# Start-up work redistributed over queues and engines, and the last pair's final layer computed in two halves

A Trainium2 kernel in raw Bass, reviewed for correctness before it was run.

## The reference

~~~python
import numpy as np
import jax
import jax.numpy as jnp
def _softmax(x, axis=-1):
    return jax.nn.softmax(x, axis=axis)
def _gelu(x):
    return jax.nn.gelu(x, approximate=True)
def _silu(x):
    return jax.nn.silu(x)
def _sigmoid(x):
    return jax.nn.sigmoid(x)
def _layernorm(x, axis=-1, eps=1e-5):
    m = jnp.mean(x, axis=axis, keepdims=True)
    v = jnp.var(x, axis=axis, keepdims=True)
    return (x - m) / jnp.sqrt(v + eps)
def _scatter_add(tgt, idx, src, axis=0):
    return tgt.at[idx].add(src)
def _segment_sum(src, seg, n):
    return jax.ops.segment_sum(src, seg, n)
kernel_name = 'mk_rec_standalone_d1_rec_6c5955'
def setup_inputs(seed: int = 0):
    np.random.seed(seed)
    _w = jnp.asarray
    def _rec_inputs():
        import jax
        import jax.numpy as jnp
        _rk = jax.random.key(seed)
        r_x = -0.000611745 + 1.00059 * jax.random.normal(jax.random.fold_in(_rk, 1), (1024, 39, 16), jnp.float32)
        return r_x
    r_x = _rec_inputs()
    def _L0_rec_setup():
        import jax, jax.numpy as jnp
        import numpy as np
        F0 = 39
        CIN_SIZES = [128, 128, 128]
        B, D = (4096, 16)
        def _cin_forward(x, weights, biases):
            x0 = x
            xk = x
            fields = [F0] + CIN_SIZES
            outs = []
            for idx, s in enumerate(CIN_SIZES):
                fk = fields[idx]
                w = weights[idx].reshape(F0, fk, s)
                out = jnp.einsum('bid,bjd,ijs->bsd', x0, xk, w) + biases[idx][None, :, None]
                outs.append(out)
                xk = out
            res = jnp.concatenate(outs[1:], axis=1)
            return jnp.sum(res, axis=-1)
        key = jax.random.key(seed)
        ks = jax.random.split(key, 7)
        fields = [F0] + CIN_SIZES
        inp = {'x': jax.random.normal(ks[0], (B, F0, D), dtype=jnp.float32)}
        for i, s in enumerate(CIN_SIZES):
            m = fields[i] * F0
            inp[f'w{i}'] = jax.random.normal(ks[1 + 2 * i], (m, s), dtype=jnp.float32) * (2.0 / (m + s)) ** 0.5
            inp[f'b{i}'] = jax.random.normal(ks[2 + 2 * i], (s,), dtype=jnp.float32) * 0.02
        return inp
    _L0_rec_all = _L0_rec_setup()
    _L0_rec_in = {k: v for k, v in _L0_rec_all.items() if k in ('w0', 'b0', 'w1', 'b1', 'w2', 'b2', )}
    del _L0_rec_all
    return {
        "r_x": r_x,
        "L0_rec_w0": _L0_rec_in["w0"],
        "L0_rec_b0": _L0_rec_in["b0"],
        "L0_rec_w1": _L0_rec_in["w1"],
        "L0_rec_b1": _L0_rec_in["b1"],
        "L0_rec_w2": _L0_rec_in["w2"],
        "L0_rec_b2": _L0_rec_in["b2"],
    }
def reference(r_x, L0_rec_w0, L0_rec_b0, L0_rec_w1, L0_rec_b1, L0_rec_w2, L0_rec_b2):
    import jax
    import jax.numpy as jnp
    def _L0_rec_ref(x, w0, b0, w1, b1, w2, b2):
        import jax, jax.numpy as jnp
        import numpy as np
        F0 = 39
        CIN_SIZES = [128, 128, 128]
        B, D = (4096, 16)
        def _cin_forward(x, weights, biases):
            x0 = x
            xk = x
            fields = [F0] + CIN_SIZES
            outs = []
            for idx, s in enumerate(CIN_SIZES):
                fk = fields[idx]
                w = weights[idx].reshape(F0, fk, s)
                out = jnp.einsum('bid,bjd,ijs->bsd', x0, xk, w) + biases[idx][None, :, None]
                outs.append(out)
                xk = out
            res = jnp.concatenate(outs[1:], axis=1)
            return jnp.sum(res, axis=-1)
        return _cin_forward(x, [w0, w1, w2], [b0, b1, b2])
    y = _L0_rec_ref(r_x, L0_rec_w0, L0_rec_b0, L0_rec_w1, L0_rec_b1, L0_rec_w2, L0_rec_b2)
    return y
_drawn_inputs = setup_inputs
def setup_inputs(seed=0):
    import zlib
    import numpy as np
    out = dict(_drawn_inputs(seed))
    spreads = {}
    factors = {'L0_rec_b0': 3.951}
    for name, (base, spread) in spreads.items():
        noise = np.random.default_rng([zlib.crc32(name.encode()), seed]).standard_normal(out[name].shape)
        drawn = base * np.exp(spread * noise) if base else spread * noise
        out[name] = jnp.asarray(drawn.astype(out[name].dtype))
    for name, factor in factors.items():
        out[name] = (out[name] * factor).astype(out[name].dtype)
    return out
~~~

## The kernel before

This version passed the check below.

~~~python
import concourse.bass as bass
from concourse import mybir
from contextlib import ExitStack
B, F, D, S = 1024, 39, 16, 128
N = B * D
CH = 1024
NCH = N // CH
HB = 512
CB = CH // D
REP = 128 // F
R3 = REP * F
SHIFTS = (F + 1) // 2
NT = -(-SHIFTS // REP)
NG = CH // 128
GB = 128 // D
FX = F + 1
PB = 2 * CB
PAIRS = NCH // 2
LOW_LAG = 2
LEAD = 4
ZR, ZHR, ZLR, XR = 5, 6, 6, 2
def rows_of(t):
    return min(REP, SHIFTS - REP * t) * F
AFTER = dict(zip((20, 22, 24, 26, 28, 30, 32), range(NT)))
SEQ = [u for i in range(F) for u in [("o1", i)] + ([("o0", AFTER[i])] if i in AFTER else [])]
U = len(SEQ)
FIELD = [SEQ.index(("o1", i)) for i in range(F)]
TILE = [SEQ.index(("o0", t)) for t in range(NT)]
ALL = range(U)
DVE_LOW = FIELD[0::3]
POOL_LOW = [k for k in FIELD if k not in DVE_LOW]
def ring(size, units):
    n = len(units)
    short = next(k for k in range(n) if (n - k * (size - 1)) % size == 0)
    long = (n - short * (size - 1)) // size
    return dict(zip(units, (s for run in [size] * long + [size - 1] * short for s in range(run))))
ZS, ZHS, ZLS = ring(ZR, ALL), ring(ZHR, FIELD), ring(ZLR, FIELD)
def present(c):
    return TILE if isinstance(c, int) and c < 0 else FIELD if isinstance(c, int) and c == NCH - 1 else list(ALL)
def count(c, k, among=ALL):
    before_first = len([u for u in TILE if u in among])
    rank = len([u for u in present(c) if u in among and u <= k])
    return rank if isinstance(c, int) and c < 0 else before_first + c * len(among) + rank
def holder(slots, c, k):
    held = [u for u in present(c) if u < k and slots.get(u) == slots[k]]
    if held:
        return c, held[-1]
    if isinstance(c, int) and c < 0:
        return None
    held = [u for u in present(c - 1) if slots.get(u) == slots[k]]
    return (c - 1, held[-1]) if held else None
PE_TURN = {1: 0, 2: 1}
PE_G = {4 + g: g for g in range(NG)}
PE_LAYER2 = {12 + n: range(6 * n, min(6 * n + 6, F)) for n in range(7)}
ACT_O1 = 2
ACT_TURN = {5: 0, 6: 1}
ACT_G = {8 + g: g for g in range(NG)}
ACT_Y2 = 22
ACT_X3 = {17: 0, 21: 1}
ACT_O0 = 36
DVE_X3 = {19: 0, 23: 1}
def cin_kernel(nc: bass.Bass, xr, xt, w0, b0, w1, b1, w2, b2, out):
    f32, f32r, bf16 = mybir.dt.float32, mybir.dt.float32r, mybir.dt.bfloat16
    ALU, ACT = mybir.AluOpType, mybir.ActivationFunctionType
    ctx = ExitStack()
    with ctx:
        def sb(name, shape, dt=f32):
            return ctx.enter_context(nc.sbuf_tensor(name, shape, dt))
        def sem(name):
            return ctx.enter_context(nc.semaphore(name))
        w1h = sb("w1h", [128, F, S], f32r)
        w1l = sb("w1l", [128, F, S], f32r)
        w2s = sb("w2s", [128, F, S])
        w0s = sb("w0s", [R3, NT, S])
        bias = sb("bias", [128, 3])
        b2x = sb("b2x", [128, 1])
        pick = sb("pick", [R3, F, S], bf16)
        one_hot = sb("one_hot", [R3, F])
        minus = sb("minus", [R3, 2])
        ident = sb("ident", [128, 128])
        ones = sb("ones", [128, NG])
        xa = sb("xa", [R3, CH])
        xs = sb("xs", [R3, XR, CH])
        x3 = sb("x3", [R3, 2, CH], bf16)
        o0 = sb("o0", [128, 2, CH])
        z = sb("z", [128, ZR, CH])
        zh = sb("zh", [128, ZHR, CH], f32r)
        zl = sb("zl", [128, ZLR, CH], f32r)
        o1 = sb("o1", [128, CH])
        o1t = sb("o1t", [128, NG, 128])
        rest = o1[0:R3, :]
        part = o1t[0:R3, 0:NG // 2, :].rearrange("p g j -> p (g j)").bitcast(bf16)
        xd = sb("xd", [128, NG, GB, FX])
        gs = sb("gs", [128, FX, PB])
        y2 = sb("y2", [128, PB])
        w1raw = gs[:, 0:F, 0:S]
        w0b = o0[0:R3, 1, 0:NT * S].rearrange("p (t s) -> p t s", t=NT)
        xb_p = [ctx.enter_context(nc.psum_tensor(f"xb{i}", [128, CH], f32)) for i in range(2)]
        o1_p = ctx.enter_context(nc.psum_tensor("o1_p", [128, CH], f32))
        misc = ctx.enter_context(nc.psum_tensor("misc", [128, 2, HB], f32))
        w1_in = [sem(f"w1_in{q}") for q in range(3)]
        w2_in, w0_in, bias_in = sem("w2_in"), sem("w0_in"), sem("bias_in")
        ones_in, xa_in, xd_in = sem("ones_in"), sem("xa_in"), sem("xd_in")
        xs_in = [sem(f"xs_in{k}") for k in range(XR)]
        zeroed, consts, picks, ones_set = sem("zeroed"), sem("consts"), sem("picks"), sem("ones_set")
        w0_ready, w1h_ready, w1l_ready, b2_ready = sem("w0_ready"), sem("w1h_ready"), sem("w1l_ready"), sem("b2_ready")
        part_ready, rest_ready, x3_ready = sem("part_ready"), sem("rest_ready"), sem("x3_ready")
        o0_ready = sem("o0_ready")
        xb_ready, z_ready, zh_ready = sem("xb_ready"), sem("z_ready"), sem("zh_ready")
        low_dve, low_pool, unit_used = sem("low_dve"), sem("low_pool"), sem("unit_used")
        half_summed, o1_ready, turned, o1t_ready = sem("half_summed"), sem("o1_ready"), sem("turned"), sem("o1t_ready")
        gs_free = sem("gs_free")
        g_summed, g_ready, y2_summed, y2_ready = sem("g_summed"), sem("g_ready"), sem("y2_summed"), sem("y2_ready")
        stored = sem("stored")
        def chunks(eng, chunk):
            chunk(0, 0, None)
            with eng.Fori(0, PAIRS - 1) as p:
                chunk(2 * p + 1, 1, p)
                chunk(2 * p + 2, 0, p)
            chunk(NCH - 1, 1, PAIRS - 1)
        def await_unit(eng, sem_, unit, among=ALL):
            if unit is not None:
                eng.wait_ge(sem_, count(*unit, among))
        def await_low(eng, unit):
            if unit is not None:
                on_dve = unit[1] in DVE_LOW
                await_unit(eng, low_dve if on_dve else low_pool, unit, DVE_LOW if on_dve else POOL_LOW)
        def first(c):
            return isinstance(c, int) and c == 0
        def last(c):
            return isinstance(c, int) and c == NCH - 1
        def make_low(eng, c, k, done):
            await_unit(eng, zh_ready, (c, k), FIELD)
            await_unit(eng, unit_used, holder(ZLS, c, k))
            eng.tensor_tensor(zl[:, ZLS[k], :], z[:, ZS[k], :], zh[:, ZHS[k], :].bitcast(f32),
                              ALU.subtract).then_inc(done, 1)
        block = ctx.enter_context(nc.Block())
        @block.sync
        def _(sp):
            def load_xa(c):
                if not first(c):
                    await_unit(sp, z_ready, (c - 2, TILE[-1]))
                for r in range(REP):
                    sp.dma_start(xa[F * r:F * r + F, :], xr[0:F, bass.ds(c * CH, CH)]).then_inc(xa_in, 16)
            def load_shifts(c, tiles):
                for t in tiles:
                    user = (c - 1, TILE[t - XR]) if t >= XR else \
                        None if first(c) else (c - 2, TILE[max(u for u in range(NT) if u % XR == t)])
                    await_unit(sp, z_ready, user)
                    for r in range(rows_of(t) // F):
                        k = REP * t + r
                        sp.dma_start(xs[F * r:F * r + F, t % XR, :], xr[k:k + F, bass.ds(c * CH, CH)])\
                          .then_inc(xs_in[t % XR], 16)
            def load_diagonal(c):
                if not first(c):
                    sp.wait_ge(g_summed, c * NG)
                src = xt[bass.ds(c * CH, CH), :].rearrange("(g b d) f -> b d g f", g=NG, b=GB)
                for b in range(GB):
                    sp.dma_start(xd[D * b:D * b + D, :, b, 0:F], src[b]).then_inc(xd_in, 16)
            def store(pair):
                sp.wait_ge(g_ready, (pair + 1) * 2 * NG)
                sp.dma_start(out[0:S, bass.ds(pair * PB, PB)], gs[:, F, :]).then_inc(stored, 16)
                sp.wait_ge(y2_ready, pair + 1)
                sp.dma_start(out[S:2 * S, bass.ds(pair * PB, PB)], y2[:, :]).then_inc(stored, 16)
                sp.wait_ge(stored, (pair + 1) * 32)
                sp.sem_inc(gs_free, 1)
            def step(c):
                if not last(c):
                    load_xa(c + 1)
                    load_shifts(c + 1, range(XR))
                load_diagonal(c)
                if not last(c):
                    load_shifts(c + 1, range(XR, NT))
            load_xa(0)
            load_shifts(0, range(XR))
            for q in range(3):
                sp.dma_start(w1raw[:, 13 * q:13 * q + 13, :],
                             w1[13 * 128 * q:13 * 128 * (q + 1), :].rearrange("(i j) s -> j i s", j=128))\
                  .then_inc(w1_in[q], 16)
            load_shifts(0, range(XR, NT))
            sp.wait_ge(ones_set, 2)
            with nc.allow_non_contiguous_dma(reason="single ones, once"):
                for b in range(GB):
                    sp.dma_start(xd[D * b:D * b + D, :, b, F:FX], ones[0:D, :]).then_inc(ones_in, 16)
            step(0)
            with sp.Fori(0, PAIRS - 1) as p:
                step(2 * p + 1)
                step(2 * p + 2)
                store(p)
            step(NCH - 1)
            store(PAIRS - 1)
            sp.wait_ge(stored, NCH * 16)
        @block.gpsimd
        def _(pool):
            pool.memset(w0b, 0.0).then_inc(zeroed, 1)
            pool.memset(ones[:, :], 1.0).then_inc(ones_set, 1)
            pool.memset(xd[:, :, :, :], 0.0).then_inc(ones_set, 1)
            pool.memset(ident[:, :], 0.0).then_inc(consts, 1)
            pool.memset(one_hot[:, :], 0.0).then_inc(consts, 1)
            pool.memset(minus[:, :], -1.0).then_inc(consts, 1)
            pool.wait_ge(consts, 3)
            for r in range(REP):
                pool.affine_select(out=one_hot[:, :], in_=one_hot[:, :], compare_op=ALU.not_equal, fill=1.0,
                                   base=-F * r, pattern=[[-1, F]], channel_multiplier=1).then_inc(consts, 1)
                pool.wait_ge(consts, 4 + r)
            for r in range(2):
                pool.affine_select(out=minus[:, r:r + 1], in_=minus[:, r:r + 1], compare_op=ALU.is_ge, fill=0.0,
                                   base=-F * (r + 1), pattern=[[0, 1]], channel_multiplier=1).then_inc(consts, 1)
            pool.affine_select(out=ident[:, :], in_=ident[:, :], compare_op=ALU.not_equal, fill=1.0,
                               base=0, pattern=[[-1, 128]], channel_multiplier=1).then_inc(consts, 1)
            def chunk(c, par, pair):
                for k in POOL_LOW:
                    make_low(pool, c, k, low_pool)
            chunks(pool, chunk)
        @block.scalar
        def _(act):
            act.wait_ge(zeroed, 1)
            for w, dst in ((w0[0], w0s), (w0[1], w0b)):
                for r in range(REP):
                    k = r if r or dst is w0s else REP
                    act.dma_start(dst[F * r:F * r + F, k // REP:k // REP + len(range(k, SHIFTS, REP)), :],
                                  w[:, k:SHIFTS:REP, :]).then_inc(w0_in, 16)
            with nc.allow_non_contiguous_dma(reason="short bias columns"):
                for k, b in enumerate((b0, b1, b2)):
                    act.dma_start(bias[:, k:k + 1], b.rearrange("(s a) -> s a", a=1)).then_inc(bias_in, 16)
            act.dma_start(w2s[:, :, :], w2.rearrange("(i j) s -> j i s", j=128)).then_inc(w2_in, 16)
            def take_part(c, k):
                if k == 0:
                    act.wait_ge(xa_in, (c + 1) * 16 * REP)
                    act.activation(part, xa[:, :], ACT.Copy).then_inc(part_ready, 1)
                else:
                    act.wait_ge(rest_ready, c + 1)
                    act.activation(part, rest, ACT.Copy).then_inc(part_ready, 1)
            def finish_o0(c, par):
                await_unit(act, unit_used, (c - 1, TILE[-1]))
                for h in range(2):
                    act.activation(o0[:, par, h * HB:(h + 1) * HB], misc[:, h, :], ACT.Identity,
                                   bias=bias[:, 0:1]).then_inc(o0_ready, 1)
            def finish_o1(c):
                for h in range(2):
                    if h == 0:
                        act.wait_ge(half_summed, c + 1)
                    else:
                        await_unit(act, unit_used, (c, FIELD[-1]))
                    act.activation(o1[:, h * HB:(h + 1) * HB], o1_p[:, h * HB:(h + 1) * HB], ACT.Identity,
                                   bias=bias[:, 1:2]).then_inc(o1_ready, 1)
            def copy_turned(c, h):
                act.wait_ge(turned, 2 * c + h + 1)
                act.activation(o1t[:, 4 * h:4 * h + 4, :].rearrange("p g j -> p (g j)"), misc[:, h, :],
                               ACT.Copy).then_inc(o1t_ready, 1)
            def copy_g(c, par, pair, g):
                if g == 0 and par == 0:
                    act.wait_ge(gs_free, pair + 1)
                act.wait_ge(g_summed, c * NG + g + 1)
                at = par * CB + g * GB
                act.activation(gs[:, :, at:at + GB], misc[:, g % 2, 0:GB * FX].rearrange("p (b f) -> p f b", b=GB),
                               ACT.Copy).then_inc(g_ready, 1)
            def finish_y2(pair):
                act.wait_ge(y2_summed, pair + 1)
                act.activation(y2[:, :], misc[:, 0, 0:PB], ACT.Identity, bias=b2x[:, 0:1]).then_inc(y2_ready, 1)
            def chunk(c, par, pair):
                for i, k in enumerate(FIELD):
                    await_unit(act, z_ready, (c, k))
                    await_unit(act, unit_used, holder(ZHS, c, k))
                    act.activation(zh[:, ZHS[k], :], z[:, ZS[k], :], ACT.Copy).then_inc(zh_ready, 1)
                    if not first(c):
                        if i == ACT_O1:
                            finish_o1(c - 1)
                        if i in ACT_TURN:
                            copy_turned(c - 1, ACT_TURN[i])
                        if i in ACT_G:
                            copy_g(c - 1, 1 - par, pair, ACT_G[i])
                        if i == ACT_Y2 and par == 0:
                            finish_y2(pair)
                    if not last(c):
                        if i in ACT_X3:
                            take_part(c + 1, ACT_X3[i])
                        if i == ACT_O0:
                            finish_o0(c + 1, 1 - par)
            take_part(0, 0)
            take_part(0, 1)
            for q in range(3):
                act.wait_ge(w1_in[q], 16)
                act.activation(w1h[:, 13 * q:13 * q + 13, :], w1raw[:, 13 * q:13 * q + 13, :], ACT.Copy)\
                   .then_inc(w1h_ready, 1)
                if q == 0:
                    act.wait_ge(bias_in, 48)
                    finish_o0(0, 0)
            chunks(act, chunk)
            finish_o1(NCH - 1)
            for h in range(2):
                copy_turned(NCH - 1, h)
            for g in range(NG):
                copy_g(NCH - 1, 1, PAIRS - 1, g)
            finish_y2(PAIRS - 1)
        @block.vector
        def _(dve):
            def make_rest(c):
                if first(c):
                    dve.wait_ge(consts, 4 + REP + 1)
                dve.wait_ge(part_ready, 2 * c + 1)
                dve.scalar_tensor_tensor(out=rest, in0=part, scalar=minus[:, 0:1], in1=xa[:, :],
                                         op0=ALU.mult, op1=ALU.add).then_inc(rest_ready, 1)
            def make_x3(c, par):
                dve.wait_ge(part_ready, 2 * c + 2)
                dve.scalar_tensor_tensor(out=x3[:, par, :], in0=part, scalar=minus[:, 1:2], in1=rest,
                                         op0=ALU.mult, op1=ALU.add).then_inc(x3_ready, 1)
            def make_pairs(c, k):
                t = SEQ[k][1]
                p = rows_of(t)
                held = [u for u in range(NT) if u % XR == t % XR]
                loads = [16 * (rows_of(u) // F) for u in held]
                dve.wait_ge(xs_in[t % XR], (c + 1) * sum(loads) + sum(loads[:held.index(t) + 1]))
                if t == 0:
                    dve.wait_ge(xa_in, (c + 2) * 16 * REP)
                dve.tensor_tensor(z[0:p, ZS[k], :], xs[0:p, t % XR, :], xa[0:p, :], ALU.mult).then_inc(z_ready, 1)
            def make_product(c, par, k):
                i = SEQ[k][1]
                dve.wait_ge(xb_ready, c * F + i + 1)
                if i == 0:
                    dve.wait_ge(o0_ready, 2 * c + 2)
                dve.tensor_tensor(z[:, ZS[k], :], xb_p[(i + par) % 2][:, :], o0[:, par, :], ALU.mult)\
                   .then_inc(z_ready, 1)
            def chunk(c, par, pair):
                now = present(c)
                for n, k in enumerate(now + [None] * LOW_LAG):
                    if k is not None:
                        user = holder(ZS, c, k)
                        if user and user[1] in TILE:
                            await_unit(dve, unit_used, user)
                        elif user:
                            await_unit(dve, zh_ready, user, FIELD)
                            await_low(dve, user)
                        make_product(c, par, k) if SEQ[k][0] == "o1" else make_pairs(c, k)
                    if n >= LOW_LAG and now[n - LOW_LAG] in DVE_LOW:
                        make_low(dve, c, now[n - LOW_LAG], low_dve)
                    if k is not None and SEQ[k][0] == "o1" and SEQ[k][1] in DVE_X3 and not last(c):
                        if DVE_X3[SEQ[k][1]] == 0:
                            make_rest(c + 1)
                        else:
                            make_x3(c + 1, 1 - par)
            make_rest(0)
            make_x3(0, 0)
            dve.wait_ge(w0_in, 16 * 2 * REP)
            ends = [(0, NT - 1, R3), (NT - 1, NT, rows_of(NT - 1))]
            for a, b, p in ends:
                dve.tensor_tensor(w0s[0:p, a:b, :], w0s[0:p, a:b, :], w0b[0:p, a:b, :], ALU.add).then_inc(w0_ready, 1)
            chunk(-1, 1, None)
            dve.wait_ge(consts, 4 + REP)
            dve.tensor_copy(pick[:, :, :], one_hot[:, :].unsqueeze(2).broadcast_to([R3, F, S])).then_inc(picks, 1)
            dve.wait_ge(bias_in, 48)
            dve.tensor_scalar(b2x[:, :], bias[:, 2:3], float(D), None, ALU.mult).then_inc(b2_ready, 1)
            for q in range(3):
                dve.wait_ge(w1h_ready, q + 1)
                dve.tensor_tensor(w1l[:, 13 * q:13 * q + 13, :], w1raw[:, 13 * q:13 * q + 13, :],
                                  w1h[:, 13 * q:13 * q + 13, :].bitcast(f32), ALU.subtract).then_inc(w1l_ready, 1)
            dve.wait_ge(w1l_ready, 3)
            dve.sem_inc(gs_free, 1)
            chunks(dve, chunk)
        @block.tensor
        def _(pe):
            def spread(c, par, i):
                if i == 0:
                    pe.wait_ge(x3_ready, c + 1)
                user = (c, FIELD[i - 2]) if i >= 2 else None if first(c) else (c - 1, FIELD[i - 2])
                await_unit(pe, z_ready, user)
                for h in range(2):
                    mm = pe.matmul(xb_p[(i + par) % 2][:, h * HB:(h + 1) * HB], pick[:, i, :],
                                   x3[:, par, h * HB:(h + 1) * HB], start=True, stop=True)
                mm.then_inc(xb_ready, 1)
            def layer1(c, i):
                k, start, stop = FIELD[i], i == 0, i == F - 1
                acc = [o1_p[:, h * HB:(h + 1) * HB] for h in range(2)]
                at = [slice(h * HB, (h + 1) * HB) for h in range(2)]
                if first(c) and i % 13 == 0:
                    pe.wait_ge(w1l_ready, i // 13 + 1)
                await_unit(pe, zh_ready, (c, k), FIELD)
                def high(h):
                    if start and not first(c):
                        pe.wait_ge(o1_ready, 2 * c - 1 + h)
                    pe.matmul(acc[h], w1h[:, i, :], zh[:, ZHS[k], at[h]], start=start, stop=False)
                    pe.matmul(acc[h], w1l[:, i, :], zh[:, ZHS[k], at[h]], start=False, stop=False)
                def low(h):
                    return pe.matmul(acc[h], w1h[:, i, :], zl[:, ZLS[k], at[h]], start=False, stop=stop)
                high(0)
                if stop:
                    await_low(pe, (c, k))
                    low(0).then_inc(half_summed, 1)
                    high(1)
                else:
                    high(1)
                    await_low(pe, (c, k))
                    low(0)
                low(1).then_inc(unit_used, 1)
            def layer0(c, par, pair, t):
                p, k = rows_of(t), TILE[t]
                await_unit(pe, z_ready, (c, k))
                if t == 0 and pair is not None:
                    if par == 0:
                        pe.wait_ge(y2_ready, pair + 1)
                    pe.wait_ge(g_ready, c * NG)
                for h in range(2):
                    mm = pe.matmul(misc[:, h, :], w0s[0:p, t, :], z[0:p, ZS[k], h * HB:(h + 1) * HB],
                                   start=(t == 0), stop=(t == NT - 1))
                mm.then_inc(unit_used, 1)
            def turn(c, h):
                pe.wait_ge(o1_ready, 2 * c + h + 1)
                if h == 0 and not last(c):
                    pe.wait_ge(o0_ready, 2 * c + 4)
                for g in range(4):
                    k = (4 * h + g) * 128
                    mm = pe.transpose(misc[:, h, g * 128:(g + 1) * 128], o1[:, k:k + 128], ident[:, :])
                mm.then_inc(turned, 1)
            def g_sum(c, g):
                if g == 0:
                    pe.wait_ge(o1t_ready, 2 * c + 2)
                    pe.wait_ge(xd_in, (c + 1) * 16 * GB)
                if g >= 2:
                    pe.wait_ge(g_ready, c * NG + g - 1)
                pe.matmul(misc[:, g % 2, 0:GB * FX], o1t[:, g, :], xd[:, g, :, :].rearrange("p b f -> p (b f)"),
                          start=True, stop=True).then_inc(g_summed, 1)
            def layer2(c, fields):
                if fields[0] == 0:
                    pe.wait_ge(g_ready, (c + 1) * NG)
                for i in fields:
                    mm = pe.matmul(misc[:, 0, 0:PB], w2s[:, i, :], gs[:, i, :], start=(i == 0), stop=(i == F - 1))
                if fields[-1] == F - 1:
                    mm.then_inc(y2_summed, 1)
            def chunk(c, par, pair):
                now = present(c)
                for n, k in enumerate(now):
                    before_first = isinstance(c, int) and c < 0
                    if n + LEAD < len(now) and SEQ[now[n + LEAD]][0] == "o1":
                        spread(c, par, SEQ[now[n + LEAD]][1])
                    elif n + LEAD >= len(now) and not last(c) and not before_first:
                        spread(c + 1, 1 - par, n + LEAD - len(now))
                    what, i = SEQ[k]
                    if what == "o0":
                        layer0(c, par, pair, i)
                        continue
                    layer1(c, i)
                    if not first(c):
                        if i in PE_TURN:
                            turn(c - 1, PE_TURN[i])
                        if i in PE_G:
                            g_sum(c - 1, PE_G[i])
                        if par == 0 and i in PE_LAYER2:
                            layer2(c - 1, PE_LAYER2[i])
            pe.wait_ge(w0_ready, 2)
            chunk(-1, 1, None)
            pe.wait_ge(picks, 1)
            for i in range(LEAD):
                spread(0, 0, i)
            pe.wait_ge(consts, 4 + REP + 2)
            pe.wait_ge(ones_in, 16 * GB)
            pe.wait_ge(w2_in, 16)
            chunks(pe, chunk)
            for h in range(2):
                turn(NCH - 1, h)
            for g in range(NG):
                g_sum(NCH - 1, g)
            layer2(NCH - 1, range(F))
def kernel(**inputs):
    import numpy as np
    import concourse.bacc as bacc
    from concourse.bass_utils import run_bass_kernel_spmd
    x = np.asarray(inputs["r_x"])
    by_field = np.ascontiguousarray(x.transpose(1, 0, 2).reshape(F, N))
    arrays = {
        "xr": np.concatenate([by_field, by_field[:SHIFTS]]),
        "xt": np.ascontiguousarray(x.transpose(0, 2, 1).reshape(N, F)),
    }
    w = np.asarray(inputs["L0_rec_w0"]).reshape(F, F, S)
    at, to = np.arange(F)[:, None], (np.arange(F)[:, None] + np.arange(SHIFTS)) % F
    arrays["w0"] = np.stack([w[at, to], w[to, at]])
    arrays["b0"] = np.ascontiguousarray(inputs["L0_rec_b0"])
    for k in (1, 2):
        arrays[f"w{k}"] = np.ascontiguousarray(inputs[f"L0_rec_w{k}"])
        arrays[f"b{k}"] = np.ascontiguousarray(inputs[f"L0_rec_b{k}"])
    nc = bacc.Bacc("TRN2", target_bir_lowering=False, num_devices=1)
    ap = {n: nc.dram_tensor(n, a.shape, mybir.dt.float32, kind="ExternalInput").ap() for n, a in arrays.items()}
    out = nc.dram_tensor("out", (2 * S, B), mybir.dt.float32, kind="ExternalOutput").ap()
    cin_kernel(nc, ap["xr"], ap["xt"], ap["w0"], ap["b0"], ap["w1"], ap["b1"], ap["w2"], ap["b2"], out)
    got = run_bass_kernel_spmd(nc, [arrays], core_ids=[0])
    return np.ascontiguousarray(got.results[0]["out"].T)
~~~

## The change

The change shortens the head and the tail of the kernel. At the start, `w1` is loaded from the scalar queue while biases and `w2` go to the sync queue. GpSimd builds `pick` and two thirds of the low weights `w1l`, and the sync engine releases `gs` once all three parts are done. At the end, the last pair's `layer2` is split by columns: the half belonging to chunk 14 runs inside chunk 15, so only 64 columns remain after the loop.

~~~diff
--- before.py
+++ after.py
@@ -102,9 +102,10 @@
         w2_in, w0_in, bias_in = sem("w2_in"), sem("w0_in"), sem("bias_in")
         ones_in, xa_in, xd_in = sem("ones_in"), sem("xa_in"), sem("xd_in")
         xs_in = [sem(f"xs_in{k}") for k in range(XR)]
         zeroed, consts, picks, ones_set = sem("zeroed"), sem("consts"), sem("picks"), sem("ones_set")
-        w0_ready, w1h_ready, w1l_ready, b2_ready = sem("w0_ready"), sem("w1h_ready"), sem("w1l_ready"), sem("b2_ready")
+        w0_ready, w1h_ready, b2_ready = sem("w0_ready"), sem("w1h_ready"), sem("b2_ready")
+        w1l_ready = [sem(f"w1l_ready{q}") for q in range(3)]
         part_ready, rest_ready, x3_ready = sem("part_ready"), sem("rest_ready"), sem("x3_ready")
         o0_ready = sem("o0_ready")
         xb_ready, z_ready, zh_ready = sem("xb_ready"), sem("z_ready"), sem("zh_ready")
         low_dve, low_pool, unit_used = sem("low_dve"), sem("low_pool"), sem("unit_used")
@@ -133,8 +134,12 @@
             await_unit(eng, zh_ready, (c, k), FIELD)
             await_unit(eng, unit_used, holder(ZLS, c, k))
             eng.tensor_tensor(zl[:, ZLS[k], :], z[:, ZS[k], :], zh[:, ZHS[k], :].bitcast(f32),
                               ALU.subtract).then_inc(done, 1)
+        def low_weights(eng, q):
+            eng.wait_ge(w1h_ready, q + 1)
+            eng.tensor_tensor(w1l[:, 13 * q:13 * q + 13, :], w1raw[:, 13 * q:13 * q + 13, :],
+                              w1h[:, 13 * q:13 * q + 13, :].bitcast(f32), ALU.subtract).then_inc(w1l_ready[q], 1)
         block = ctx.enter_context(nc.Block())
         @block.sync
         def _(sp):
             def load_xa(c):
@@ -156,12 +161,12 @@
                     sp.wait_ge(g_summed, c * NG)
                 src = xt[bass.ds(c * CH, CH), :].rearrange("(g b d) f -> b d g f", g=NG, b=GB)
                 for b in range(GB):
                     sp.dma_start(xd[D * b:D * b + D, :, b, 0:F], src[b]).then_inc(xd_in, 16)
-            def store(pair):
+            def store(pair, sums):
                 sp.wait_ge(g_ready, (pair + 1) * 2 * NG)
                 sp.dma_start(out[0:S, bass.ds(pair * PB, PB)], gs[:, F, :]).then_inc(stored, 16)
-                sp.wait_ge(y2_ready, pair + 1)
+                sp.wait_ge(y2_ready, sums)
                 sp.dma_start(out[S:2 * S, bass.ds(pair * PB, PB)], y2[:, :]).then_inc(stored, 16)
                 sp.wait_ge(stored, (pair + 1) * 32)
                 sp.sem_inc(gs_free, 1)
             def step(c):
@@ -172,24 +177,27 @@
                 if not last(c):
                     load_shifts(c + 1, range(XR, NT))
             load_xa(0)
             load_shifts(0, range(XR))
-            for q in range(3):
-                sp.dma_start(w1raw[:, 13 * q:13 * q + 13, :],
-                             w1[13 * 128 * q:13 * 128 * (q + 1), :].rearrange("(i j) s -> j i s", j=128))\
-                  .then_inc(w1_in[q], 16)
+            with nc.allow_non_contiguous_dma(reason="short bias columns"):
+                for k, b in enumerate((b0, b1, b2)):
+                    sp.dma_start(bias[:, k:k + 1], b.rearrange("(s a) -> s a", a=1)).then_inc(bias_in, 16)
             load_shifts(0, range(XR, NT))
             sp.wait_ge(ones_set, 2)
             with nc.allow_non_contiguous_dma(reason="single ones, once"):
                 for b in range(GB):
                     sp.dma_start(xd[D * b:D * b + D, :, b, F:FX], ones[0:D, :]).then_inc(ones_in, 16)
+            sp.dma_start(w2s[:, :, :], w2.rearrange("(i j) s -> j i s", j=128)).then_inc(w2_in, 16)
+            for q in range(3):
+                sp.wait_ge(w1l_ready[q], 1)
+            sp.sem_inc(gs_free, 1)
             step(0)
             with sp.Fori(0, PAIRS - 1) as p:
                 step(2 * p + 1)
                 step(2 * p + 2)
-                store(p)
+                store(p, p + 1)
             step(NCH - 1)
-            store(PAIRS - 1)
+            store(PAIRS - 1, PAIRS + 1)
             sp.wait_ge(stored, NCH * 16)
         @block.gpsimd
         def _(pool):
             pool.memset(w0b, 0.0).then_inc(zeroed, 1)
@@ -207,8 +215,12 @@
                 pool.affine_select(out=minus[:, r:r + 1], in_=minus[:, r:r + 1], compare_op=ALU.is_ge, fill=0.0,
                                    base=-F * (r + 1), pattern=[[0, 1]], channel_multiplier=1).then_inc(consts, 1)
             pool.affine_select(out=ident[:, :], in_=ident[:, :], compare_op=ALU.not_equal, fill=1.0,
                                base=0, pattern=[[-1, 128]], channel_multiplier=1).then_inc(consts, 1)
+            pool.wait_ge(consts, 4 + REP)
+            pool.tensor_copy(pick[:, :, :], one_hot[:, :].unsqueeze(2).broadcast_to([R3, F, S])).then_inc(picks, 1)
+            for q in (1, 2):
+                low_weights(pool, q)
             def chunk(c, par, pair):
                 for k in POOL_LOW:
                     make_low(pool, c, k, low_pool)
             chunks(pool, chunk)
@@ -219,12 +231,12 @@
                 for r in range(REP):
                     k = r if r or dst is w0s else REP
                     act.dma_start(dst[F * r:F * r + F, k // REP:k // REP + len(range(k, SHIFTS, REP)), :],
                                   w[:, k:SHIFTS:REP, :]).then_inc(w0_in, 16)
-            with nc.allow_non_contiguous_dma(reason="short bias columns"):
-                for k, b in enumerate((b0, b1, b2)):
-                    act.dma_start(bias[:, k:k + 1], b.rearrange("(s a) -> s a", a=1)).then_inc(bias_in, 16)
-            act.dma_start(w2s[:, :, :], w2.rearrange("(i j) s -> j i s", j=128)).then_inc(w2_in, 16)
+            for q in range(3):
+                act.dma_start(w1raw[:, 13 * q:13 * q + 13, :],
+                              w1[13 * 128 * q:13 * 128 * (q + 1), :].rearrange("(i j) s -> j i s", j=128))\
+                   .then_inc(w1_in[q], 16)
             def take_part(c, k):
                 if k == 0:
                     act.wait_ge(xa_in, (c + 1) * 16 * REP)
                     act.activation(part, xa[:, :], ACT.Copy).then_inc(part_ready, 1)
@@ -254,11 +266,11 @@
                 act.wait_ge(g_summed, c * NG + g + 1)
                 at = par * CB + g * GB
                 act.activation(gs[:, :, at:at + GB], misc[:, g % 2, 0:GB * FX].rearrange("p (b f) -> p f b", b=GB),
                                ACT.Copy).then_inc(g_ready, 1)
-            def finish_y2(pair):
-                act.wait_ge(y2_summed, pair + 1)
-                act.activation(y2[:, :], misc[:, 0, 0:PB], ACT.Identity, bias=b2x[:, 0:1]).then_inc(y2_ready, 1)
+            def finish_y2(n, a=0, b=PB):
+                act.wait_ge(y2_summed, n + 1)
+                act.activation(y2[:, a:b], misc[:, 0, 0:b - a], ACT.Identity, bias=b2x[:, 0:1]).then_inc(y2_ready, 1)
             def chunk(c, par, pair):
                 for i, k in enumerate(FIELD):
                     await_unit(act, z_ready, (c, k))
                     await_unit(act, unit_used, holder(ZHS, c, k))
@@ -271,8 +283,10 @@
                         if i in ACT_G:
                             copy_g(c - 1, 1 - par, pair, ACT_G[i])
                         if i == ACT_Y2 and par == 0:
                             finish_y2(pair)
+                        if i == ACT_Y2 and last(c):
+                            finish_y2(pair, 0, CB)
                     if not last(c):
                         if i in ACT_X3:
                             take_part(c + 1, ACT_X3[i])
                         if i == ACT_O0:
@@ -282,18 +296,17 @@
             for q in range(3):
                 act.wait_ge(w1_in[q], 16)
                 act.activation(w1h[:, 13 * q:13 * q + 13, :], w1raw[:, 13 * q:13 * q + 13, :], ACT.Copy)\
                    .then_inc(w1h_ready, 1)
-                if q == 0:
-                    act.wait_ge(bias_in, 48)
-                    finish_o0(0, 0)
+            act.wait_ge(bias_in, 48)
+            finish_o0(0, 0)
             chunks(act, chunk)
             finish_o1(NCH - 1)
             for h in range(2):
                 copy_turned(NCH - 1, h)
             for g in range(NG):
                 copy_g(NCH - 1, 1, PAIRS - 1, g)
-            finish_y2(PAIRS - 1)
+            finish_y2(PAIRS, CB, PB)
         @block.vector
         def _(dve):
             def make_rest(c):
                 if first(c):
@@ -345,18 +358,11 @@
             ends = [(0, NT - 1, R3), (NT - 1, NT, rows_of(NT - 1))]
             for a, b, p in ends:
                 dve.tensor_tensor(w0s[0:p, a:b, :], w0s[0:p, a:b, :], w0b[0:p, a:b, :], ALU.add).then_inc(w0_ready, 1)
             chunk(-1, 1, None)
-            dve.wait_ge(consts, 4 + REP)
-            dve.tensor_copy(pick[:, :, :], one_hot[:, :].unsqueeze(2).broadcast_to([R3, F, S])).then_inc(picks, 1)
+            low_weights(dve, 0)
             dve.wait_ge(bias_in, 48)
             dve.tensor_scalar(b2x[:, :], bias[:, 2:3], float(D), None, ALU.mult).then_inc(b2_ready, 1)
-            for q in range(3):
-                dve.wait_ge(w1h_ready, q + 1)
-                dve.tensor_tensor(w1l[:, 13 * q:13 * q + 13, :], w1raw[:, 13 * q:13 * q + 13, :],
-                                  w1h[:, 13 * q:13 * q + 13, :].bitcast(f32), ALU.subtract).then_inc(w1l_ready, 1)
-            dve.wait_ge(w1l_ready, 3)
-            dve.sem_inc(gs_free, 1)
             chunks(dve, chunk)
         @block.tensor
         def _(pe):
             def spread(c, par, i):
@@ -372,9 +378,9 @@
                 k, start, stop = FIELD[i], i == 0, i == F - 1
                 acc = [o1_p[:, h * HB:(h + 1) * HB] for h in range(2)]
                 at = [slice(h * HB, (h + 1) * HB) for h in range(2)]
                 if first(c) and i % 13 == 0:
-                    pe.wait_ge(w1l_ready, i // 13 + 1)
+                    pe.wait_ge(w1l_ready[i // 13], 1)
                 await_unit(pe, zh_ready, (c, k), FIELD)
                 def high(h):
                     if start and not first(c):
                         pe.wait_ge(o1_ready, 2 * c - 1 + h)
@@ -418,13 +424,13 @@
                 if g >= 2:
                     pe.wait_ge(g_ready, c * NG + g - 1)
                 pe.matmul(misc[:, g % 2, 0:GB * FX], o1t[:, g, :], xd[:, g, :, :].rearrange("p b f -> p (b f)"),
                           start=True, stop=True).then_inc(g_summed, 1)
-            def layer2(c, fields):
+            def layer2(c, fields, a=0, b=PB):
                 if fields[0] == 0:
                     pe.wait_ge(g_ready, (c + 1) * NG)
                 for i in fields:
-                    mm = pe.matmul(misc[:, 0, 0:PB], w2s[:, i, :], gs[:, i, :], start=(i == 0), stop=(i == F - 1))
+                    mm = pe.matmul(misc[:, 0, 0:b - a], w2s[:, i, :], gs[:, i, a:b], start=(i == 0), stop=(i == F - 1))
                 if fields[-1] == F - 1:
                     mm.then_inc(y2_summed, 1)
             def chunk(c, par, pair):
                 now = present(c)
@@ -445,8 +451,10 @@
                         if i in PE_G:
                             g_sum(c - 1, PE_G[i])
                         if par == 0 and i in PE_LAYER2:
                             layer2(c - 1, PE_LAYER2[i])
+                        if last(c) and i in PE_LAYER2:
+                            layer2(c - 1, PE_LAYER2[i], 0, CB)
             pe.wait_ge(w0_ready, 2)
             chunk(-1, 1, None)
             pe.wait_ge(picks, 1)
             for i in range(LEAD):
@@ -458,9 +466,9 @@
             for h in range(2):
                 turn(NCH - 1, h)
             for g in range(NG):
                 g_sum(NCH - 1, g)
-            layer2(NCH - 1, range(F))
+            layer2(NCH - 1, range(F), CB, PB)
 def kernel(**inputs):
     import numpy as np
     import concourse.bacc as bacc
     from concourse.bass_utils import run_bass_kernel_spmd
~~~

## The check

The check is the build for the chip, then a run in the instruction-level simulator with its race detector on. The run must end, and the outputs must be finite and agree with the reference within bounds. The ways it can end:

A. it passes
B. a data race: two accesses to the same memory (SBUF, PSUM or DRAM) that nothing orders, a PSUM bank conflict among them
C. a semaphore race: a wait that different increments can meet, or an increment or clear that is not ordered with a wait and can change what the wait sees
D. deadlock or hang: instructions wait on each other for ever, whether the build finds the cycle, the simulator stops, or the run times out
E. NaN or inf turns up in an output or on the way
F. wrong values: finite, but they differ from the reference by more than the check allows
G. a read of memory that was never written or still holds another tile's data, or an access out of bounds
H. the build refuses the kernel: no space, an operand or instruction that the hardware rules do not allow, or a check of the builder such as low-precision accumulation
I. the chip stops the program with an error

## The review, before the run

**`w1raw` over `gs` (highest risk).**
- `w1raw` is `gs[:, 0:F, 0:S]`. Its readers are ACT (`w1h`), DVE (part 0) and GpSimd (parts 1 and 2).
- The first overwrite is `copy_g(0, 0, 0, 0)`, behind `act.wait_ge(gs_free, pair + 1)`.
- SP does `sp.wait_ge(w1l_ready[q], 1)` for all three parts, then `sp.sem_inc(gs_free, 1)`, so every read comes first.
- Each part has its own semaphore, so DVE and GpSimd increments cannot stand in for each other. PE waits on `w1l_ready[i // 13]` at i = 0, 13, 26.
- `w1h` reaches PE transitively, because `low_weights` first waits on `w1h_ready`.

**Start-up deadlock.**
- SP now blocks before `step(0)`. By then it has issued `xa`, all shifts, biases, ones and `w2`.
- The `w1l` parts need ACT's `w1h`, which needs `w1_in` (ACT queue), `xa_in` and `rest_ready`. DVE also needs the chunk 0 shifts and `w0_in`. None depends on `step(0)`.
- `load_shifts(0, range(XR, NT))` waits for DVE tiles of chunk -1, which run before `low_weights(dve, 0)`.
- `finish_o0(0, 0)` now follows all three `w1h` copies. It needs `unit_used` 7 from PE's chunk -1, which does not wait for it.

**`pick` on GpSimd.**
- `consts` is 6 after the three `one_hot` selects, and the copy waits for 7. PE waits on `picks`.
- The cast from f32 to bf16 with a zero-step source uses only SBUF.
- GpSimd already writes f32r through `tensor_tensor` in `make_low`, so `low_weights` there is no new operand form.

**`b2x`.** No engine waits on `b2_ready`. The write precedes chunk 0's products in DVE order, and ACT waits on `z_ready` from those. The old version relied on the same order.

**Counts at the tail.**
- Chunks 2, 4, …, 14 give seven `y2_summed`. Chunk 15 gives the eighth and the final `layer2` the ninth.
- `finish_y2(pair, 0, CB)` with pair 7 waits for 8; `finish_y2(PAIRS, CB, PB)` waits for 9.
- `store(PAIRS - 1, PAIRS + 1)` waits for `y2_ready` 9, so both halves are written. Looped stores still wait for `p + 1`.
- `gs_free` reaches 1 + 7 = 8, which is what chunk 15's `copy_g` asks for. Inside the loop `last(c)` is false because `c` is not an int.

**`y2` reuse.** Pair 6's store reads `y2`. SP raises `gs_free` to 8 only after `stored` 224. ACT waits for that at i = 8 of chunk 15, before writing `y2[:, 0:64]` at i = 22.

**`misc` bank 0 (least trusted place).**
- In chunk 15, PE's `layer2` at i = 12 waits for `g_ready` 15·8 = 120, so all eight copies for chunk 14 have left both banks.
- The group stays open from i = 12 to 18. `turn` ends at i = 2 and `g_sum` at i = 11, and chunk 15 has no tile units, so no other start touches the bank.
- `finish_y2` then reads it. The next PE write is `turn(15, 0)`, which has no `y2_ready` wait.
- It waits for `o1_ready` 31. ACT issues that after `finish_y2` on its in-order queue, so the read is done. The old tail ordered the reads of `copy_g(14, 6)` and `copy_g(14, 7)` by ACT's order too.

**Waiting cycle in chunk 15.**
- PE at i = 12 needs ACT to pass i = 15. Field 15 needs `spread(15)`, issued at n = 11, z from unit 10's slot, and `zh` from field 9's slot; all are available.
- ACT at i = 22 needs PE through i = 18. Low 18 comes after product 20 on DVE, whose spread was issued at n = 16.
- `store(6)` needs nothing from chunk 15.

**Columns.** Chunk 14 fills `gs` columns 0–63 and chunk 15 fills 64–127, matching the slices of `gs` and `y2`. `misc[:, 0, 0:64]` serves both. Numerics are unchanged.

**Other checks.** `bias_in` still totals 48, and `w2_in` 16 is issued before SP blocks. No SBUF or PSUM is added.

A 0.92, B 0.02, C 0.01, D 0.02, E 0.003, F 0.01, G 0.005, H 0.01, I 0.002

Forecast: A.

## The result

The version passed the check.

## Why

The change passed, so every trace below agrees with the run. The slips named with each are not run.

**`gs`, which also holds `w1raw`.** The raw weights lie in `gs[:, 0:F, 0:S]`, and `copy_g(0, 0, 0, 0)` is the first to write over them. ACT stops there at `act.wait_ge(gs_free, pair + 1)`. SP gives that first count only after `sp.wait_ge(w1l_ready[q], 1)` for all three parts. The parts now come from DVE (part 0) and GpSimd (parts 1 and 2), and each part has its own semaphore. With the former single counter, a GpSimd part could have met PE's wait for part 0: two engines' increments would have answered one wait.

**The start of SP.** SP now stops before `step(0)`. The three parts need `w1_in` (issued by ACT), `xa_in`, the chunk 0 shifts, `w0_in` and `w1h_ready`. All of these are issued before that stop or on another queue. `w2_in`, which PE awaits before its chunks, is also issued first. Had the three waits been put above `load_shifts(0, range(XR, NT))`, DVE's chunk -1 would have lacked its later shifts. `low_weights(dve, 0)`, which follows it in DVE order, would never have run.

**The counts of the split sum.** The loop runs `PAIRS - 1` = 7 trips and adds seven to `y2_summed`. Chunk 15 adds the eighth and the tail the ninth. ACT waits `n + 1`: 8 for `finish_y2(pair, 0, CB)` with pair 7, and 9 for `finish_y2(PAIRS, CB, PB)`. The last store waits for `PAIRS + 1` = 9. Had it kept `pair + 1`, it would have waited for 8 and could have read columns 64 to 127 of `y2` before their last write.

**`misc` bank 0.**
- In chunk 15, `layer2` starts at field 12 and waits for `g_ready` 120, which covers all copies of chunk 14.
- The last turn and the last `g_sum` come at fields 2 and 11. Chunk 15 has no tile units, so nothing else starts a group in that bank before the sum closes at field 18.
- The next writer is `turn(15, 0)`, which waits for `o1_ready` 31. ACT gives that in `finish_o1(15)`, which follows `finish_y2` at field 22 in ACT's order.
- No separate `y2_ready` wait is needed as long as that order holds.

**`y2`.** SP raises `gs_free` to 8 after `stored` reaches 224, when pair 6 has been stored. ACT waits for 8 at field 8 of chunk 15, before it writes `y2[:, 0:64]` at field 22.

**No waiting cycle in chunk 15.** It uses the same field numbers for turns, `g_sum`, copies and `layer2` as chunks 2, 4, …, 14 of the earlier version, which passed. Unlike those it has no tile units, and its `copy_g` waits for `gs_free` 8 at field 8. `store(6)`, which gives that count, needs nothing from chunk 15.

**What the evidence leaves open.** One pass does not show which of these waits is needed on its own. It also does not say whether the kernel became faster.

## On a chip

The order at `misc` bank 0 rests on ACT finishing `finish_y2` before `finish_o1(15)`; the Trainium skill's "PSUM — Partial Sum Buffer" calls ScalarE's queue strict FIFO and says that two engines on one bank and quadrant at once raise an error, so a chip run could show a broken order as an error, though a clean run would not prove the order. How the chip rounds the f32r low weights that GpSimd now writes, and whether moving `pick` and the low weights there saves time, nothing shown settles.

## The review in hindsight

The forecast was right. The deciding step was at `misc` bank 0, which the review ranked least trusted. It noticed that `turn(15, 0)` has no `y2_ready` wait, then closed the gap with "It waits for `o1_ready` 31. ACT issues that after `finish_y2` on its in-order queue". It also found that the old tail leaned on the same ACT order for the copies of chunk 14's last two `g_sum` results, and the old version had passed.

The counting was done with numbers at each place where the split could slip: 8 and 9 for the sums, 9 for the last store, 8 for `gs_free`, 224 for `stored`.

One gap is small but real: "Numerics are unchanged" is stated without argument, although two thirds of the low weights are now subtracted on another engine. The sentence on operand forms, that GpSimd already runs such a subtraction in `make_low`, comes near to that argument but is not tied to it.

The search for a cycle in chunk 15 was right and was needed. The same field numbers already ran in chunks 2, 4, …, 14, but those have tile units and no `gs_free` wait in `copy_g`, so they do not settle chunk 15 alone.

## What to carry to other kernels

When work behind one counting semaphore is shared out to two engines, give each part its own semaphore, so that no engine's increment can answer a wait meant for the other. When one sum is split in two, recount every wait on its semaphores through the last trip and the tail, the store's wait included. When a PSUM bank gets a new use, name the next writer of that bank and find the wait that puts it after the new reader, even if that wait is on another semaphore and holds only through an engine's own order. In that case, check that the increment is attached to a later engine instruction of the reading engine or to a drain, not to a `nop` or a `sem_inc`.
